# A change to a kernel

A Trainium2 kernel in raw Bass. Each change is traced through the code before it is run; then its result is given, and at the end why.

## The inputs

From the reference program:

~~~python
kernel_name = 'mk_prb_d1_jaxref_r8_47442a'
_drawn_inputs = setup_inputs
def setup_inputs(seed: int=0):
    np.random.seed(seed)
    _w = jnp.asarray
    def _L0_attn_setup():
        import jax, jax.numpy as jnp
        import numpy as np
        B, N, D_MODEL, H = (4, 256, 128, 16)
        key = jax.random.key(seed)
        k1, k2, k3 = jax.random.split(key, 3)
        x = jax.random.normal(k1, (B, N, D_MODEL), dtype=jnp.float32)
        Wqkv = jax.random.normal(k2, (3 * D_MODEL, D_MODEL), dtype=jnp.float32) * 0.02
        bqkv = jnp.zeros((3 * D_MODEL,), dtype=jnp.float32)
        Wo = jax.random.normal(k3, (D_MODEL, D_MODEL), dtype=jnp.float32) * 0.02
        bo = jnp.zeros((D_MODEL,), dtype=jnp.float32)
        return {'x': x, 'Wqkv': Wqkv, 'bqkv': bqkv, 'Wo': Wo, 'bo': bo}
    _L0_attn_in = _L0_attn_setup()
    def _L0_ffn_setup():
        import jax, jax.numpy as jnp
        import numpy as np
        B, S, E, H, NE, TOP_K = (4, 256, 128, 256, 8, 2)
        key = jax.random.key(seed)
        ks = jax.random.split(key, 5)
        s = 0.02
        return {'x': jax.random.normal(ks[0], (B, S, E), jnp.float32), 'w1': jax.random.normal(ks[1], (NE, E, H), jnp.float32) * s, 'b1': jnp.zeros((NE, H), jnp.float32), 'w2': jax.random.normal(ks[2], (NE, H, H), jnp.float32) * s, 'b2': jnp.zeros((NE, H), jnp.float32), 'w3': jax.random.normal(ks[3], (NE, H, E), jnp.float32) * s, 'b3': jnp.zeros((NE, E), jnp.float32), 'gate_w': jax.random.normal(ks[4], (E, NE), jnp.float32) * s, 'gate_b': jnp.zeros((NE,), jnp.float32)}
    _L0_ffn_in = _L0_ffn_setup()
    _d = {'L0_attn_x': _L0_attn_in['x'], 'L0_attn_Wqkv': _L0_attn_in['Wqkv'], 'L0_attn_bqkv': _L0_attn_in['bqkv'], 'L0_attn_Wo': _L0_attn_in['Wo'], 'L0_attn_bo': _L0_attn_in['bo'], 'L0_ffn_w1': _L0_ffn_in['w1'], 'L0_ffn_b1': _L0_ffn_in['b1'], 'L0_ffn_w2': _L0_ffn_in['w2'], 'L0_ffn_b2': _L0_ffn_in['b2'], 'L0_ffn_w3': _L0_ffn_in['w3'], 'L0_ffn_b3': _L0_ffn_in['b3'], 'L0_ffn_gate_w': _L0_ffn_in['gate_w'], 'L0_ffn_gate_b': _L0_ffn_in['gate_b']}
    _x0 = _d['L0_attn_x']
    _d['L0_attn_x'] = jax.random.normal(jax.random.fold_in(jax.random.key(seed), 1), (16, 512, 128), dtype=_x0.dtype)
    del _x0
    return _d
def setup_inputs(seed=0):
    import zlib
    import numpy as np
    out = dict(_drawn_inputs(seed))
    spreads = {'L0_attn_bqkv': (0.0, 0.357),
     'L0_attn_bo': (0.0, 0.1),
     'L0_ffn_b1': (0.0, 0.8),
     'L0_ffn_b2': (0.0, 0.8),
     'L0_ffn_b3': (0.0, 0.334),
     'L0_ffn_gate_b': (0.0, 0.474)}
    factors = {'L0_attn_Wqkv': 8.0,
     'L0_ffn_w1': 8.0,
     'L0_ffn_w2': 8.0,
     'L0_ffn_w3': 8.0,
     'L0_ffn_gate_w': 2.89}
    for name, (base, spread) in spreads.items():
        noise = np.random.default_rng([zlib.crc32(name.encode()), seed]).standard_normal(out[name].shape)
        drawn = base * np.exp(spread * noise) if base else spread * noise
        out[name] = jnp.asarray(drawn.astype(out[name].dtype))
    for name, factor in factors.items():
        out[name] = (out[name] * factor).astype(out[name].dtype)
    return out
~~~

## The kernel

This version passes the check below. Parts that the changes do not touch are left out, as marked.

~~~python
import concourse.bass as bass
from concourse import mybir
from contextlib import ExitStack
F32, BF16, I32, U32 = mybir.dt.float32, mybir.dt.bfloat16, mybir.dt.int32, mybir.dt.uint32
ALU, ACT, AX = mybir.AluOpType, mybir.ActivationFunctionType, mybir.AxisListType
P = 128
HEADS, HD = 16, 8
NB, SEQ, D = 16, 512, 128
CH = SEQ // P
TILES = NB * CH
NE, HID = 8, 256
SPLITS = 3
STACK = SPLITS * SPLITS * HD
SROWS = STACK + SPLITS
QUAD = 4
UNITS = HEADS // QUAD * CH
VW = 9 * HEADS + 24
SLOT = 256
ETILES = 72
WCOLS = HID + 2 * HID + 2 * D + D + 4
W2AT, W3AT, B3AT, BIAT = HID, 3 * HID, 3 * HID + 2 * D, 3 * HID + 3 * D
MOE0, MOE1, PER = 4, 10, 12
assert (MOE1 - MOE0) * PER == ETILES and ETILES * SLOT >= 2 * NB * SEQ + NE * (SLOT - 1)
EPS = 1e-5
SCALE = 1.0 / float(HD) ** 0.5
def build_block_kernel(nc, x, wq, wk, wv, wo, bq, bk, bv, bo, gate_w, gate_b, wall, ident, tri, iota, prio, out):
    with ExitStack() as ctx:
        def sb(name, shape, dt=F32):
            return ctx.enter_context(nc.sbuf_tensor(name, shape, dt))
        def sem(name):
            return ctx.enter_context(nc.semaphore(name))
        xn = sb("xn", [P, TILES, D])
        wq_s, wk_s, wv_s, wo_s = (sb(n, [P, P]) for n in ("wq_s", "wk_s", "wv_s", "wo_s"))
        bq_s, bk_s = sb("bq_s", [P, 1]), sb("bk_s", [P, 1])
        bv_s, bo_s = sb("bv_s", [P, D]), sb("bo_s", [P, D])
        gw_s, gb_s = sb("gw_s", [P, NE]), sb("gb_s", [P, NE])
        ident_s, ident_b = sb("ident_s", [P, P]), sb("ident_b", [P, P], BF16)
        prio_s, iota_s = sb("prio_s", [P, NE]), sb("iota_s", [P, ETILES])
        stats, small = sb("stats", [P, TILES, 6]), sb("small", [P, 6, TILES])
        gate1, gate2 = sb("gate1", [P, TILES]), sb("gate2", [P, TILES])
        slots = sb("slots", [P, 2, TILES], U32)
        etile = sb("etile", [P, ETILES], U32)
        xq_rows, xv_rows = sb("xq_rows", [P, CH, D]), sb("xv_rows", [P, CH, D])
        xqT, xvT = sb("xqT", [P, SEQ]), sb("xvT", [P, SEQ])
        qk_f, qk_r = sb("qk_f", [P, 2, SEQ]), sb("qk_r", [P, SEQ])
        parts = sb("parts", [P, 2, SPLITS, SEQ], BF16)
        qstack = [sb(f"qstack{i}", [P, HEADS, SEQ], BF16) for i in range(2)]
        kstack = [sb(f"kstack{i}", [P, HEADS, SEQ], BF16) for i in range(2)]
        v_s = [sb(f"v_s{i}", [P, CH, VW]) for i in range(2)]
        probs = sb("probs", [P, CH, QUAD, SEQ])
        mx, mr = sb("mx", [P, CH, HEADS]), sb("mr", [P, CH, HEADS])
# ... lines 52 to 59 left out
        xT = [sb(f"xT{i}", [P, SLOT]) for i in range(2)]
        h1, h2 = sb("h1", [P, 2, SLOT]), sb("h2", [P, 2, SLOT])
        ring = probs[:, :, :, :].rearrange("p a b c -> p (a b c)")
        def blocks(n, count):
            return ring[:, n * SEQ:(n + count) * SEQ]
        first_f = [qk_f] + [blocks(2 * g, 2).rearrange("p (s t) -> p s t", s=2) for g in range(2)]
        first_parts = [parts] + [blocks(4 + SPLITS * g, SPLITS).bitcast(BF16)
                                 .rearrange("p (s i t) -> p s i t", s=2, i=SPLITS) for g in range(2)]
        gate_xT = [blocks(10 + i, 1) for i in range(2)]
        flat = lambda a: a[:, :, :].rearrange("p c d -> p (c d)")
        wide = [w_e[i][:, k * SEQ:(k + 1) * SEQ] for i in range(3) for k in range(2)] + [flat(h2)]
        zeros = flat(h1)
        pair_b = flat(xs[0]).bitcast(BF16)
        tri_b, ones_b = flat(xs[1])[:, 0:64].bitcast(BF16), flat(xs[1])[:, 64:128].bitcast(BF16)
        tri_f = flat(xs[2])[:, 0:P]
        v3 = lambda a: a.rearrange("p (t e) -> p t e", e=NE)
        tok = lambda a: a[:, :, None].to_broadcast([P, TILES, NE])
        per_e = lambda a: a[:, None, :].to_broadcast([P, TILES, NE])
        col = [flat(ys[k // 4])[:, k % 4 * TILES:(k % 4 + 1) * TILES] for k in range(8)]
        logit, shifted, ex, w_gate = wide[0:4]
        picks, rank = wide[4:6], wide[6]
        counts, end, base = xT[0][:, 0:5 * NE], xT[1][:, 0:NE], xT[1][:, NE:2 * NE]
        gathered = [w_e[i][:, 0:2 * CH * D].rearrange("p (k d) -> p k d", d=D) for i in range(2)]
        outbuf = [w_e[2][:, i * CH * D:(i + 1) * CH * D].rearrange("p (c d) -> p c d", d=D) for i in range(2)]
        psS = ctx.enter_context(nc.psum_tensor("psS", [P, 4, 512], F32))
        psM = ctx.enter_context(nc.psum_tensor("psM", [P, 2, 512], F32))
        psV = ctx.enter_context(nc.psum_tensor("psV", [P, 512], F32))
        psX = ctx.enter_context(nc.psum_tensor("psX", [P, 512], F32))
        first_banks = [psM[:, 0, :], psM[:, 1, :], psX[:, :], psS[:, 3, :]]
        max_banks = first_banks[0:3]
        psMT = psX[:, 0:256].bitcast(BF16)
        stack_d = nc.dram_tensor("stack_rows", [2, 2, HEADS, STACK, SEQ], BF16, kind="Internal").ap()
        max_d = nc.dram_tensor("max_rows", [2, SPLITS * HEADS, SEQ], BF16, kind="Internal").ap()
        xs_d = nc.dram_tensor("slot_rows", [ETILES * SLOT, D], F32, kind="Internal").ap()
        ys_d = nc.dram_tensor("slot_outs", [ETILES * SLOT, D], F32, kind="Internal").ap()
        xs_v = xs_d.rearrange("(n p c) d -> n p (c d)", p=P, c=2)
        ys_v = ys_d.rearrange("(n p c) d -> n p (c d)", p=P, c=2)
        x_v = x.rearrange("b (p c) d -> b p (c d)", c=CH)
        out_v = out.rearrange("b (p c) d -> b p (c d)", c=CH)
        LN_GROUPS = 4
        s_const, s_zero, s_cst, s_zset = sem("s_const"), sem("s_zero"), sem("s_cst"), sem("s_zset")
        s_ones = sem("s_ones")
        ROWS = 16 * 2 * SPLITS
        CLEAR = 8 * P
        CONSTANTS = 16 * 14
        s_x = [sem(f"s_x{i}") for i in range(LN_GROUPS)]
        s_dve, s_pool = sem("s_dve"), sem("s_pool")
        s_var, s_sd = sem("s_var"), sem("s_sd")
        s_xn = sem("s_xn")
        s_gxt, s_gx, s_logit = sem("s_gxt"), sem("s_gx"), sem("s_logit")
        s_lread = sem("s_lread")
        s_gshift, s_gexp, s_gsum = sem("s_gshift"), sem("s_gexp"), sem("s_gsum")
        s_gdve, s_gpool = sem("s_gdve"), sem("s_gpool")
        s_etile = sem("s_etile")
        s_base = sem("s_base")
        s_pick, s_rank, s_ranked, s_slots = sem("s_pick"), sem("s_rank"), sem("s_ranked"), sem("s_slots")
        s_xqrow, s_xqt, s_xq = sem("s_xqrow"), sem("s_xqt"), sem("s_xq")
        s_xvrow, s_xvt, s_xv = sem("s_xvrow"), sem("s_xvt"), sem("s_xv")
        s_qp, s_kp, s_qf, s_kf = sem("s_qp"), sem("s_kp"), sem("s_qf"), sem("s_kf")
        s_part, s_rows = sem("s_part"), sem("s_rows")
        s_stack = [[sem(f"s_stack{i}{q}") for q in range(HEADS // QUAD)] for i in range(2)]
        s_vp, s_v = sem("s_vp"), sem("s_v")
        s_mxmm, s_mx, s_mp = sem("s_mxmm"), sem("s_mx"), sem("s_mp")
# ... lines 123 to 129 left out
        s_xs = [sem(f"s_xs{i}") for i in range(3)]
        s_yst = [sem(f"s_yst{i}") for i in range(3)]
        s_xt, s_xT, s_h1m, s_h1 = sem("s_xt"), sem("s_xT"), sem("s_h1m"), sem("s_h1")
        s_h2m, s_h2, s_ym, s_y = sem("s_h2m"), sem("s_h2"), sem("s_ym"), sem("s_y")
        s_gath = [sem(f"s_gath{i}") for i in range(2)]
        s_out = [sem(f"s_out{i}") for i in range(2)]
        AHEAD = 1
        s_half, s_comb = sem("s_half"), sem("s_comb")
        s_settled = sem("s_settled")
        MAX_UNITS = 15
        AUX = ["max_turn", "xv_turn", "pv_last", "xq_turn", "out0", "out1", "out2", "out3", "q_proj", "v_proj",
               "att_turn", "k_proj", "wo"]
        AUX_MOE = ["max_turn", "pv_last", "xq_turn", "xv_turn", "q_proj", "v_proj", "k_proj",
                   "out0", "out1", "out2", "out3", "att_turn", "wo"]
        def between(b, moe):
            if not moe:
                return [(a, None) for a in AUX if (has_qk(b) or a not in ("xq_turn", "q_proj", "k_proj"))
                        and (has_next(b) or a not in ("max_turn", "xv_turn", "v_proj"))]
            aux = [(a, None) for a in AUX_MOE]
# ... lines 149 to 158 left out
        def turned_out(c, moe):
            return (psV[:, :], psM[:, 1, :], psM[:, 0, :], psX[:, :])[c] if moe else psS[:, c, :]
        def settle(eng):
            eng.sem_inc(s_settled, 1)
        def has_qk(b):
            return not isinstance(b, int) or b + 3 < NB
        def has_next(b):
            return not isinstance(b, int) or b + 1 < NB
        COMBINED = {10: range(0, 3), 11: range(3, 6), 12: range(6, 8), 13: range(8, 10), 14: range(10, 12),
                    15: range(12, 15)}
        def combined(b):
            return COMBINED.get(b, range(0)) if isinstance(b, int) else range(0)
        def batches(eng, body, loop_first=True):
            if loop_first:
                with eng.Fori(0, MOE0 // 2) as i:
# ... lines 174 to 183 left out
        block = ctx.enter_context(nc.Block())
        @block.sync
        def _(sp):
            for dst, src in ((xn[:, 0:2 * CH, :].rearrange("p (b c) d -> p b (c d)", c=CH), x_v[0:2]),
                             (xn[:, 2 * CH:4 * CH, :].rearrange("p (b c) d -> p b (c d)", c=CH), x_v[2:4])):
                sp.dma_start(dst, src.rearrange("b p k -> p b k")).then_inc(s_x[0], 16)
            for dst, src in ((ident_s[:, :], ident), (wq_s[:, :], wq), (wk_s[:, :], wk), (wv_s[:, :], wv),
                             (wo_s[:, :], wo), (bq_s[:, :], bq), (bk_s[:, :], bk),
                             (bv_s[:, :], bv.partition_broadcast(P)), (bo_s[:, :], bo.partition_broadcast(P)),
                             (gw_s[:, :], gate_w), (gb_s[:, :], gate_b.partition_broadcast(P)),
                             (prio_s[:, :], prio.partition_broadcast(P)), (iota_s[:, :], iota.partition_broadcast(P)),
                             (tri_f, tri)):
                sp.dma_start(dst, src).then_inc(s_const, 16)
            for b in range(4, NB, 2):
                sp.dma_start(xn[:, CH * b:CH * (b + 2), :].rearrange("p (b c) d -> p b (c d)", c=CH),
                             x_v[b:b + 2].rearrange("b p k -> p b k")).then_inc(s_x[b // 4], 16)
            def clear(first, last):
                for r in range(first * CLEAR, last * CLEAR, CLEAR):
                    sp.dma_start(xs_d[r:r + CLEAR, :].rearrange("(p r) d -> p (r d)", p=P)
                                 .rearrange("p (i k) -> p i k", i=2),
                                 zeros[:, None, :].to_broadcast([P, 2, SEQ])).then_inc(s_zero, 16)
            def write_rows(g, pair, par, parts=parts):
                sp.wait_ge(s_part, 8 * (g + 1))
                settle(sp)
                if not isinstance(g, int) or g >= 2:
                    for q in range(HEADS // QUAD):
                        sp.wait_ge(s_stack[par][q], 32 * pair)
                for i in range(SPLITS):
                    for side in range(2):
# ... lines 213 to 217 left out
            def read_rows(par, q):
                for side, stack in ((0, qstack), (1, kstack)):
                    sp.dma_start(stack[par][0:STACK, QUAD * q:QUAD * (q + 1), :],
                                 stack_d[side, par, QUAD * q:QUAD * (q + 1)].rearrange("h r t -> r h t")).then_inc(s_stack[par][q], 16)
            def write_max(g, par):
                sp.wait_ge(s_mT, g + 1)
                sp.dma_start(max_d[par], mT[:, :]).then_inc(s_mw, 16)
            def read_max(g, par):
                sp.wait_ge(s_mw, 16 * (g + 1))
                sp.dma_start(qstack[par][STACK:SROWS, :, :],
                             max_d[par].rearrange("(s h) t -> s h t", s=SPLITS)).then_inc(s_mrow, 16)
            def expert_of(n):
                return sp.value_load(etile[0:1, bass.ds(n, 1)], min_val=0, max_val=NE - 1)
            def load_weights(e, t):
                sp.dma_start(w_e[t % 3][:, :], wall[bass.ds(e, 1)].rearrange("e p n -> (e p) n")) \
                    .then_inc(s_w[t % 3], 16)
            def load_rows(n, t):
                sp.dma_start(xs[t % 3][:, :, :].rearrange("p c d -> p (c d)"),
                             xs_v[bass.ds(n, 1)].rearrange("n p k -> (n p) k")).then_inc(s_xs[t % 3], 16)
# ... lines 237 to 299 left out
            def store_out(g):
                sp.wait_ge(s_comb, g + 1)
                sp.dma_start(out_v[g], outbuf[g % 2].rearrange("p c d -> p (c d)")).then_inc(s_out[g % 2], 16)
# ... lines 303 to 307 left out
        def _(pool):
# ... lines 309 to 326 left out
            def link(ins):
                done[0] += 1
                ins.then_inc(s_pool, 1)
                pool.wait_ge(s_pool, done[0])
            def over_experts(dst, src, last=link):
                four = flat(ys[2])[:, 0:4 * TILES].rearrange("p (t e) -> p t e", e=4)
                two = flat(xs[2])[:, P:P + 2 * TILES].rearrange("p (t e) -> p t e", e=2)
                link(pool.tensor_tensor(four, src[:, :, 0:4], src[:, :, 4:8], ALU.add))
                link(pool.tensor_tensor(two, four[:, :, 0:2], four[:, :, 2:4], ALU.add))
                last(pool.tensor_tensor(dst[:, :, None], two[:, :, 0:1], two[:, :, 1:2], ALU.add))
            def route():
                w, tmp = w_gate, wide[1]
                pool.wait_ge(s_gdve, 1)
                pool.tensor_tensor(v3(shifted), v3(logit), tok(col[0]), ALU.subtract).then_inc(s_gshift, 1)
                pool.wait_ge(s_gexp, 1)
                over_experts(col[1], v3(ex), lambda ins: ins.then_inc(s_gsum, 1))
                pool.wait_ge(s_gdve, 2)
                pool.tensor_tensor(v3(w), v3(ex), tok(col[2]), ALU.mult).then_inc(s_gpool, 1)
                for k in range(2):
                    pool.wait_ge(s_gdve, 3 + 2 * k)
                    pool.tensor_tensor(v3(rank), v3(rank), per_e(prio_s[:, :]), ALU.mult).then_inc(s_gpool, 1)
                    pool.wait_ge(s_gdve, 4 + 2 * k)
                    if k == 0:
                        link(pool.tensor_tensor(w, w, picks[0], ALU.subtract))
                        pool.tensor_tensor(w, w, picks[0], ALU.subtract).then_inc(s_gpool, 1)
                pool.tensor_tensor(pair_b, picks[0], picks[1], ALU.add).then_inc(s_pick, 1)
                in_tile, total = wide[0:2]
                pool.wait_ge(s_ranked, 3)
                a, b_, n = wide[2], wide[3], 1
                while n < TILES:
                    link(pool.tensor_scalar(b_[:, 0:n * NE], a[:, 0:n * NE], 1.0, 0.0, ALU.mult, ALU.add))
                    link(pool.tensor_tensor(b_[:, n * NE:], a[:, n * NE:], a[:, :-n * NE], ALU.add))
                    a, b_, n = b_, a, 2 * n
                link(pool.tensor_tensor(rank, a, total, ALU.subtract))
                link(pool.tensor_tensor(rank, rank, in_tile, ALU.add))
                pool.wait_ge(s_base, 1)
                link(pool.tensor_tensor(v3(rank), v3(rank), per_e(base), ALU.add))
                for k in range(2):
                    link(pool.tensor_tensor(tmp, picks[k], rank, ALU.mult))
                    over_experts(col[4 + k], v3(tmp))
                    ins = pool.tensor_scalar(slots[:, k, :], col[4 + k], 1.0, 0.0, ALU.mult, ALU.add)
                    if k == 0:
                        link(ins)
                ins.then_inc(s_slots, 1)
            def scatter(g):
                for t in range(CH * g, CH * (g + 1)):
                    for k in range(2):
                        pool.indirect_dma_start(
                            out=xs_d, out_offset=bass.IndirectOffsetOnAxis(ap=slots[:, k, t:t + 1], axis=0),
                            in_=xn[:, t, :], in_offset=None).then_inc(s_scat, 16)
            def gather(g):
                if g >= 2:
                    pool.wait_ge(s_comb, g - 1)
                for k in range(2):
                    for c in range(CH):
                        t = CH * g + c
                        pool.indirect_dma_start(
                            out=gathered[g % 2][:, CH * k + c, :], out_offset=None, in_=ys_d,
                            in_offset=bass.IndirectOffsetOnAxis(ap=slots[:, k, t:t + 1], axis=0)) \
                            .then_inc(s_gath[g % 2], 16)
# ... lines 387 to 389 left out
            pool.wait_ge(s_ones, 1)
            pool.memset(kstack[0][64:96, :, :], 1.0).then_inc(s_ones, 1)
            pool.wait_ge(s_ones, 2)
            for g in range(3):
                split(g, first_f[g], first_parts[g], True)
                if g == 0:
                    pool.memset(kstack[1][64:96, :, :], 1.0).then_inc(s_ones, 1)
                    pool.wait_ge(s_ones, 3)
                    pool.memset(v_s[1][:, :, :], 1.0).then_inc(s_ones, 1)
                    pool.wait_ge(s_ones, 4)
            def body(b, i, par, moe):
                if isinstance(b, int) and b < MOE0:
                    if b == 0:
                        route()
                        pool.wait_ge(s_slots, 1)
                        pool.wait_ge(s_zero, 16 * ETILES * SLOT // CLEAR)
                        pool.wait_ge(s_xn, LN_GROUPS)
                    else:
                        pool.wait_ge(s_res, AHEAD + b)
                    for g in range(4 * b, 4 * b + 4):
                        scatter(g)
                for g in combined(b):
                    if g == 0:
                        for i in range(3):
                            pool.wait_ge(s_yst[i], 16 * AHEAD + 16 * ETILES // 3)
                    gather(g)
                pool.wait_ge(s_xres, 16 * (b + 1))
                pool.tensor_tensor(xres[:, :, :], xres[:, :, :], bo_s[:, None, :].to_broadcast([P, CH, D]),
                                   ALU.add).then_inc(s_xb, 1)
                if has_qk(b):
                    split(b + 3)
# ... lines 421 to 424 left out
        def _(act):
            def deviation(i):
                act.wait_ge(s_var, i + 1)
                t0, t1 = TILES // LN_GROUPS * i, TILES // LN_GROUPS * (i + 1)
                act.activation(small[:, 3, t0:t1], small[:, 2, t0:t1], ACT.Sqrt).then_inc(s_sd, 1)
            def step(kind, t, b):
                if kind == "pv_last":
                    act.wait_ge(s_pvu, UNITS * (b + 1))
                    act.activation(ot[:, 3, :], psV[:, :], ACT.Copy).then_inc(s_ot, 1)
                elif kind == "xq_turn":
                    act.wait_ge(s_xqt, b + 4)
                    act.activation(xqT[:, :], psX[:, :], ACT.Copy).then_inc(s_xq, 1)
                elif kind == "q_proj":
                    act.wait_ge(s_qp, b + 4)
                    act.wait_ge(s_part, 8 * (b + 3))
                    act.activation(qk_f[:, 0, :], psM[:, 1, :], ACT.Identity, bias=bq_s[:, 0:1]).then_inc(s_qf, 1)
                elif kind == "k_proj":
                    act.wait_ge(s_kp, b + 4)
                    act.activation(qk_f[:, 1, :], psX[:, :], ACT.Identity, bias=bk_s[:, 0:1]).then_inc(s_kf, 1)
                elif kind == "att_turn":
                    act.wait_ge(s_att, b + 1)
                    act.activation(attT[:, :], psV[:, :], ACT.Copy).then_inc(s_attT, 1)
                elif kind in ("up", "mid"):
                    n = PER * (b - MOE0) + t
                    mm, done, bank, dst, at = (s_h1m, s_h1, 0, h1, BIAT) if kind == "up" else \
                        (s_h2m, s_h2, 1, h2, BIAT + 2)
                    act.wait_ge(mm, n + 1)
                    for c in range(2):
                        act.activation(dst[:, c, :], psS[:, bank, c * SLOT:(c + 1) * SLOT], ACT.Gelu,
                                       bias=w_e[t % 3][:, at + c:at + c + 1]).then_inc(done, 1)
            act.wait_ge(s_const, CONSTANTS)
            deviation(0)
            for g in range(3):
                act.wait_ge(s_xqt, g + 1)
                if g == 1:
                    act.wait_ge(s_vp, 1)
                act.activation(xqT[:, :], psS[:, g, :], ACT.Copy).then_inc(s_xq, 1)
                act.wait_ge(s_qp, g + 1)
                act.activation(first_f[g][:, 0, :], psM[:, 1, :], ACT.Identity, bias=bq_s[:, 0:1]).then_inc(s_qf, 1)
                act.wait_ge(s_kp, g + 1)
                act.activation(first_f[g][:, 1, :], psX[:, :], ACT.Identity, bias=bk_s[:, 0:1]).then_inc(s_kf, 1)
            for g in range(NB):
                if g % 4 == 0 and g // 4 + 1 < LN_GROUPS:
                    deviation(g // 4 + 1)
                act.wait_ge(s_gxt, g + 1)
                if g >= 2:
                    act.wait_ge(s_logit, g - 1)
                act.activation(gate_xT[g % 2], psS[:, g % 3, :], ACT.Copy).then_inc(s_gx, 1)
            act.wait_ge(s_gshift, 1)
            act.activation(ex, shifted, ACT.Exp).then_inc(s_gexp, 1)
            act.wait_ge(s_rank, 1)
            for dst, i in ((wide[0], 0), (wide[1], 1), (wide[2], 1)):
                act.activation(dst, psM[:, i, :], ACT.Copy).then_inc(s_ranked, 1)
            act.wait_ge(s_logit, NB)
            act.wait_ge(s_rows, 3 * ROWS)
            def body(b, i, par, moe):
                for u in range(UNITS):
                    for half in range(2):
                        act.wait_ge(s_st, 2 * UNITS * b + 2 * u + half + 1)
                        if u >= CH and half == 0:
                            act.wait_ge(s_pvu, UNITS * b + u - CH + 1)
                        act.activation(probs[:, u % CH, 2 * half:2 * half + 2, :],
                                       psS[:, 2 * half:2 * half + 2, :], ACT.Exp, scale=SCALE).then_inc(s_exp, 1)
                    if u % CH == 0 and u:
                        q = u // CH - 1
                        act.wait_ge(s_pvu, UNITS * b + CH * (q + 1))
                        act.activation(ot[:, q, :], psV[:, :], ACT.Copy).then_inc(s_ot, 1)
                for kind, t in between(b, moe):
                    step(kind, t, b)
            batches(act, body)
        @block.tensor
        def _(pe):
            def turn_rows(dst, rows, done):
                for c in range(CH):
                    mm = pe.transpose(dst[:, c * P:(c + 1) * P], rows[:, c, :], ident_s[:, :])
                mm.then_inc(done, 1)
            def max_tiles(g, pair, par, first, last):
                for i in range(first, last):
                    h, c = i // CH, i % CH
                    if i % (QUAD * CH) == 0:
                        pe.wait_ge(s_stack[par][h // QUAD], 32 * (pair + 1))
                    if i >= 3:
                        pe.wait_ge(s_mx, 4 * HEADS * g + i - 2)
                    pe.matmul(max_banks[i % 3], qstack[par][0:STACK, h, c * P:(c + 1) * P],
                              kstack[par][0:STACK, h, :], start=True, stop=True).then_inc(s_mxmm, 1)
            def pv_unit(b, par, u):
                q, kc = u // CH, u % CH
# ... lines 512 to 523 left out
            def step(kind, t, b, par, moe=False):
# ... lines 525 to 530 left out
                elif kind == "xv_turn":
                    pe.wait_ge(s_xvrow, 16 * (b + 1))
                    pe.wait_ge(s_mx, 4 * HEADS * (b + 2))
                    turn_rows(psM[:, 0, :], xv_rows, s_xvt)
                elif kind == "max_turn":
# ... lines 536 to 540 left out
                elif kind == "q_proj":
                    pe.wait_ge(s_xq, b + 4)
                    pe.matmul(psM[:, 1, :], wq_s[:, :], xqT[:, :], start=True, stop=True).then_inc(s_qp, 1)
                elif kind == "k_proj":
                    pe.matmul(psX[:, :], wk_s[:, :], xqT[:, :], start=True, stop=True).then_inc(s_kp, 1)
                elif kind == "v_proj":
                    pe.wait_ge(s_xv, b + 2)
# ... lines 548 to 601 left out
                        if t:
                            pe.wait_ge(s_y, AHEAD + n)
                        for c in range(2):
                            for k in range(2):
                                at = W3AT + k * D
                                mm = pe.matmul(psS[:, 3, c * P:(c + 1) * P], h2[:, k, c * P:(c + 1) * P],
                                               w[:, at:at + D], start=(k == 0), stop=(k == 1))
                        mm.then_inc(s_ym, 1)
            pe.wait_ge(s_const, CONSTANTS)
            pe.sem_inc(s_xvt, AHEAD)
            pe.wait_ge(s_xn, 1)
            for g in range(3):
                turn_rows(psS[:, g, :], xn[:, CH * g:CH * (g + 1), :], s_xqt)
            for g in range(3):
                pe.wait_ge(s_xq, g + 1)
                if g:
                    pe.wait_ge(s_qf, g)
                pe.matmul(psM[:, 1, :], wq_s[:, :], xqT[:, :], start=True, stop=True).then_inc(s_qp, 1)
                if g:
                    pe.wait_ge(s_kf, g)
                pe.matmul(psX[:, :], wk_s[:, :], xqT[:, :], start=True, stop=True).then_inc(s_kp, 1)
                if g == 0:
                    for c in range(CH):
                        mm = pe.matmul(psM[:, 0, c * P:(c + 1) * P], xqT[:, c * P:(c + 1) * P], wv_s[:, :],
                                       start=True, stop=True)
                    mm.then_inc(s_vp, 1)
            def gate(g):
                if g < NB:
                    if g % 4 == 0:
                        pe.wait_ge(s_xn, g // 4 + 1)
                    if g >= 3:
                        pe.wait_ge(s_gx, g - 2)
                    turn_rows(psS[:, g % 3, :], xn[:, CH * g:CH * (g + 1), :], s_gxt)
                if g:
                    pe.wait_ge(s_gx, g)
                    for c in range(CH):
                        at = NE * (CH * (g - 1) + c)
                        mm = pe.matmul(psV[:, at:at + NE], gate_xT[(g - 1) % 2][:, c * P:(c + 1) * P], gw_s[:, :],
                                       start=True, stop=True)
                    mm.then_inc(s_logit, 1)
            pe.wait_ge(s_v, 1)
            pe.wait_ge(s_qf, 3)
            pe.wait_ge(s_kf, 3)
            before = NB // 2 + 1
            for g in range(before):
                gate(g)
            for h in range(HEADS):
                if before + h <= NB:
                    gate(before + h)
                if h % QUAD == 0:
                    pe.wait_ge(s_stack[0][h // QUAD], 32)
                for c in range(CH):
                    if h:
                        pe.wait_ge(s_mx, CH * (h - 1) + c + 1)
                    pe.matmul(first_banks[c], qstack[0][0:STACK, h, c * P:(c + 1) * P],
                              kstack[0][0:STACK, h, :], start=True, stop=True).then_inc(s_mxmm, 1)
            pe.wait_ge(s_lread, 1)
            pe.wait_ge(s_cst, 1)
            step("max_turn", None, -1, 1)
            pe.wait_ge(s_pick, 1)
            pe.wait_ge(s_mx, 4 * HEADS)
            for i, m in enumerate((tri_b, ones_b)):
                mm = pe.matmul(psM[:, i, :], m, pair_b, start=True, stop=True)
            mm.then_inc(s_rank, 1)
            pe.wait_ge(s_ranked, 3)
            pe.wait_ge(s_mT, 1)
            def body(b, i, par, moe):
                if moe:
                    pe.wait_ge(s_y, AHEAD + PER * (b - MOE0))
                elif isinstance(b, int):
                    pe.wait_ge(s_y, AHEAD + ETILES)
                pe.wait_ge(s_mrow, 16 * (b + 1))
                tiles = [min(4 * HEADS, 4 * HEADS * u // MAX_UNITS) for u in range(UNITS + 1)]
                for u in range(UNITS):
                    q, kc = u // CH, u % CH
                    cuts = [min(tiles[u] + n, tiles[u + 1]) for n in range(3)] + [tiles[u + 1]]
                    for half in range(2):
                        if u:
                            pe.wait_ge(s_exp, 2 * UNITS * b + 2 * u + half - 1)
                        for j in range(2 * half, 2 * half + 2):
                            h = QUAD * q + j
                            mm = pe.matmul(psS[:, j, :], kstack[par][0:SROWS, h, kc * P:(kc + 1) * P],
                                           qstack[par][0:SROWS, h, :], start=True, stop=True)
                        mm.then_inc(s_st, 1)
                        if u == 0 and half == 0:
                            pe.wait_ge(s_v, b + 1)
                            pe.wait_ge(s_qf, min(b + 3, NB) if isinstance(b, int) else b + 3)
                            pe.wait_ge(s_kf, min(b + 3, NB) if isinstance(b, int) else b + 3)
                        if has_next(b):
                            max_tiles(b + 1, i + (par + 1) // 2, 1 - par, cuts[half], cuts[half + 1])
                    if u:
                        pv_unit(b, par, u - 1)
                    if has_next(b):
                        max_tiles(b + 1, i + (par + 1) // 2, 1 - par, cuts[2], cuts[3])
                for kind, t in between(b, moe):
                    step(kind, t, b, par, moe)
            batches(pe, body)
        @block.vector
        def _(dve):
            done = [0]
            def link(ins):
                done[0] += 1
                ins.then_inc(s_dve, 1)
                dve.wait_ge(s_dve, done[0])
            dve.sem_inc(s_res, AHEAD)
# ... lines 707 to 710 left out
            def layer_norm(i):
                t0, t1 = TILES // LN_GROUPS * i, TILES // LN_GROUPS * (i + 1)
                dve.wait_ge(s_x[i], 16 * 2)
                for t in range(t0, t1):
                    ins = dve.bn_stats(stats[:, t, :], xn[:, t, :])
                link(ins)
                st = stats[:, t0:t1, :]
                mean, tmp, var, sd, rstd, sq = (small[:, k, t0:t1] for k in range(6))
                dve.tensor_tensor(sq, st[:, :, 1], st[:, :, 4], ALU.subtract)
                dve.tensor_tensor(tmp, st[:, :, 2], st[:, :, 5], ALU.add)
                link(dve.tensor_tensor(mean, st[:, :, 1], st[:, :, 4], ALU.add))
                dve.tensor_scalar(mean, mean, 0.5, None, ALU.mult)
                link(dve.tensor_tensor(sq, sq, sq, ALU.mult))
                link(dve.tensor_scalar(sq, sq, 0.25, EPS, ALU.mult, ALU.add))
                dve.scalar_tensor_tensor(out=var, in0=tmp, scalar=1.0 / D, in1=sq, op0=ALU.mult,
                                         op1=ALU.add).then_inc(s_var, 1)
                dve.wait_ge(s_sd, i + 1)
                link(dve.reciprocal(rstd, sd))
                for t in range(t0, t1):
                    ins = dve.tensor_scalar(xn[:, t, :], xn[:, t, :], small[:, 0, t:t + 1], small[:, 4, t:t + 1],
                                            ALU.subtract, ALU.mult)
                ins.then_inc(s_xn, 1)
            def max_unit(g, h, banks=max_banks):
                for c in range(CH):
                    dve.wait_ge(s_mxmm, 4 * HEADS * g + CH * h + c + 1)
                    dve.reduce_max(mx[:, c, h:h + 1], banks[(CH * h + c) % len(banks)], AX.X).then_inc(s_mx, 1)
            def split_max(g):
                part = [mparts[:, :, HEADS * i:HEADS * (i + 1)] for i in range(SPLITS)]
                dve.wait_ge(s_mx, 4 * HEADS * (g + 1))
                dve.tensor_scalar(part[0], mx[:, :, :], -1.0, None, ALU.mult).then_inc(s_mp, 1)
                dve.wait_ge(s_mp, 4 * g + 1)
                dve.scalar_tensor_tensor(out=mr[:, :, :], in0=mx[:, :, :], scalar=-1.0, in1=part[0], op0=ALU.mult,
                                         op1=ALU.subtract).then_inc(s_mp, 1)
                dve.wait_ge(s_mp, 4 * g + 2)
                dve.tensor_copy(part[1], mr[:, :, :]).then_inc(s_mp, 1)
                dve.wait_ge(s_mp, 4 * g + 3)
                dve.tensor_tensor(part[2], mr[:, :, :], part[1], ALU.subtract).then_inc(s_mp, 1)
            def step(kind, t, b, par, moe=False):
                if kind == "xv_turn":
                    dve.wait_ge(s_xvt, b + 2)
                    dve.tensor_copy(xvT[:, :], psM[:, 0, :]).then_inc(s_xv, 1)
                elif kind == "max_turn":
                    dve.wait_ge(s_mt, b + 2)
                    if not (isinstance(b, int) and b < 0):
                        dve.wait_ge(s_mw, 16 * (b + 1))
                    dve.tensor_copy(mT[:, :], psMT[0:SPLITS * HEADS, :]).then_inc(s_mT, 1)
                elif kind == "v_proj":
                    dve.wait_ge(s_vp, b + 2)
                    v = v_s[1 - par][:, :, 0:9 * HEADS].rearrange("p c (h e) -> p c h e", e=9)[:, :, :, 0:HD]
                    dve.tensor_tensor(v, psM[:, 0, :].rearrange("p (c h e) -> p c h e", c=CH, e=HD),
                                      bv_s[:, None, :].to_broadcast([P, CH, D])
                                      .rearrange("p c (h e) -> p c h e", e=HD), ALU.add).then_inc(s_v, 1)
                elif kind in ("out0", "out1", "out2", "out3"):
                    c = int(kind[3])
                    src = turned_out(c, moe).rearrange("p (h e) -> p h e", e=32)
                    dve.wait_ge(s_outt, CH * b + c + 1)
                    dve.reciprocal(rden[:, c, :], src[:, :, HD]).then_inc(s_rd, 1)
                    dve.wait_ge(s_rd, CH * b + c + 1)
                    dve.tensor_tensor(att[:, c, :].rearrange("p (h e) -> p h e", e=HD), src[:, :, 0:HD],
                                      rden[:, c, :, None].to_broadcast([P, HEADS, HD]), ALU.mult).then_inc(s_norm, 1)
                elif kind == "wo":
                    dve.wait_ge(s_wo, b + 1)
                    dve.wait_ge(s_xb, b + 1)
                    if not (isinstance(b, int) and b >= MOE0):
                        scattered(b)
                    dve.tensor_tensor(xn[:, bass.ds(CH * b, CH), :], psV[:, :].rearrange("p (c d) -> p c d", d=D),
                                      xres[:, :, :], ALU.add).then_inc(s_res, 1)
                elif kind == "slot_turn":
                    n = PER * (b - MOE0) + t
                    dve.wait_ge(s_xt, n + 1)
                    dve.tensor_copy(xT[t % 2][:, :], psS[:, 2, 0:SLOT]).then_inc(s_xT, 1)
                elif kind == "down":
                    n = PER * (b - MOE0) + t
                    dve.wait_ge(s_ym, n + 1)
                    dve.wait_ge(s_yst[t % 3], 16 * AHEAD + 16 * (PER // 3 * (b - MOE0) + t // 3))
                    w = w_e[t % 3][:, B3AT:B3AT + D]
                    dve.tensor_tensor(ys[t % 3][:, :, :], psS[:, 3, 0:2 * D].rearrange("p (c d) -> p c d", d=D),
                                      w[:, None, :].to_broadcast([P, 2, D]), ALU.add).then_inc(s_y, 1)
            def scattered(b):
                if is_moe[0]:
                    dve.wait_ge(s_scat, 2 * 16 * TILES)
                else:
                    dve.wait_ge(s_scat, 2 * 16 * 4 * CH * (b + 1))
            is_moe = [False]
            ROUTED = (8, 10, 11, 12, 13, 15)
            def route(n):
                if n == 0:
                    dve.wait_ge(s_logit, NB)
                    dve.tensor_tensor(v3(logit), v3(psV[:, :]), per_e(gb_s[:, :]), ALU.add).then_inc(s_lread, 1)
                    dve.wait_ge(s_lread, 1)
                    dve.tensor_reduce(col[0], v3(logit), AX.X, ALU.max).then_inc(s_gdve, 1)
                elif n == 1:
                    dve.wait_ge(s_gsum, 1)
                    dve.reciprocal(col[2], col[1]).then_inc(s_gdve, 1)
                else:
                    k = n // 2 - 1
                    gate = (gate1, gate2)[k]
                    dve.wait_ge(s_gpool, n - 1)
                    if n % 2 == 0:
                        link(dve.tensor_reduce(gate[:, :], v3(w_gate), AX.X, ALU.max))
                        dve.tensor_tensor(v3(rank), v3(w_gate), tok(gate[:, :]), ALU.is_equal).then_inc(s_gdve, 1)
                    else:
                        link(dve.tensor_reduce(col[3], v3(rank), AX.X, ALU.max))
                        dve.tensor_tensor(v3(picks[k]), v3(rank), tok(col[3]), ALU.is_equal).then_inc(s_gdve, 1)
            def place_experts():
                dve.wait_ge(s_ranked, 2)
# ... lines 817 to 830 left out
                link(dve.tensor_tensor(base, end, counts[:, 0:NE], ALU.subtract))
                dve.tensor_scalar(base, base, float(SLOT), None, ALU.mult).then_inc(s_base, 1)
                c = stats[:, :, :].rearrange("p t k -> p (t k)")
                for t0 in range(0, ETILES, ETILES // 2):
# ... lines 835 to 840 left out
                    if t0 == 0:
                        link(ins)
                ins.then_inc(s_etile, 1)
            def combine(g):
                if g >= 2:
# ... lines 846 to 848 left out
                for k, gate in enumerate((gate1, gate2)):
                    for c in range(CH):
                        t = CH * g + c
                        before = xn[:, t, :] if k == 0 else outbuf[g % 2][:, c, :]
                        ins = dve.scalar_tensor_tensor(
                            out=outbuf[g % 2][:, c, :], in0=gathered[g % 2][:, CH * k + c, :],
                            scalar=gate[:, t:t + 1], in1=before, op0=ALU.mult, op1=ALU.add)
                    ins.then_inc((s_half, s_comb)[k], 1)
                    if k == 0:
                        dve.wait_ge(s_half, g + 1)
            layer_norm(0)
            dve.wait_ge(s_const, CONSTANTS)
            dve.tensor_copy(ident_b[:, :], ident_s[:, :])
            dve.tensor_copy(tri_b, tri_f)
            dve.memset(ones_b, 1.0).then_inc(s_cst, 1)
            dve.wait_ge(s_ones, 1)
            step("v_proj", None, -1, 1)
            for i in range(1, LN_GROUPS):
                layer_norm(i)
            for h in range(HEADS):
                max_unit(0, h, first_banks)
                if h in ROUTED:
                    route(ROUTED.index(h))
            split_max(0)
            step("max_turn", None, -1, 1)
            place_experts()
            dve.wait_ge(s_ones, 4)
            def body(b, i, par, moe):
                is_moe[0] = moe
                late = list(combined(b))
                for u in range(UNITS):
                    if has_next(b):
                        max_unit(b + 1, u)
                    if u in (5, 10) and late:
                        combine(late.pop(0))
                if has_next(b):
                    split_max(b + 1)
                for kind, t in between(b, moe):
                    step(kind, t, b, par, moe)
                    if kind == "out3" and late:
                        combine(late.pop(0))
            batches(dve, body)
            combine(NB - 1)
def kernel(**inputs):
# ... lines 893 to 907 left out
        b2.reshape(NE, 2, P).transpose(0, 2, 1)], axis=2)
# ... lines 909 to 919 left out
    args = [nc.dram_tensor(f"in_{n}", a.shape, F32, kind="ExternalInput").ap() for n, a in arrays.items()]
    out = nc.dram_tensor("out", x.shape, F32, kind="ExternalOutput").ap()
# ... lines 922 to 925 left out
~~~

## The check

Each version is built for the chip and then run in the instruction-level simulator with its race detector on. The run must end, and the outputs must be finite and agree with the reference within bounds. A version can fail by a data race, a semaphore race, a deadlock, NaN or inf, wrong values, a read of memory that it has not written, or a refusal by the build. The simulator fills memory that was never written with NaN and refuses most reads of bytes that still belong to an earlier tile. The race detector takes semaphore waits and drains, with what follows from them, as order. Queue order serves between TensorE's matmuls and transposes, except in the row-tile case below; on another engine it does not order a compute instruction's write after an earlier compute instruction's read, whatever the distance. It also counts as data races, when nothing orders them, two engines on one PSUM bank and 32-partition quadrant, reads included; two matmuls from different row tiles of one tiling mode into one bank and quadrant; and two Pool instructions in which different Q7 cores both read or both write the same 16 partitions, the cores being counted from each operand's start partition. A wait on an engine's compute instruction covers its earlier compute instructions. Most reads of SBUF or PSUM bytes last written under another tensor's name are refused, padding included.

## Change 1, to the kernel above

~~~diff
--- before.py
+++ after.py
@@ -33,7 +33,7 @@
         wq_s, wk_s, wv_s, wo_s = (sb(n, [P, P]) for n in ("wq_s", "wk_s", "wv_s", "wo_s"))
         bq_s, bk_s = sb("bq_s", [P, 1]), sb("bk_s", [P, 1])
         bv_s, bo_s = sb("bv_s", [P, D]), sb("bo_s", [P, D])
-        gw_s, gb_s = sb("gw_s", [P, NE]), sb("gb_s", [P, NE])
+        gw_s, gb_s = sb("gw_s", [P, 32]), sb("gb_s", [P, NE])
         ident_s, ident_b = sb("ident_s", [P, P]), sb("ident_b", [P, P], BF16)
         prio_s, iota_s = sb("prio_s", [P, NE]), sb("iota_s", [P, ETILES])
         stats, small = sb("stats", [P, TILES, 6]), sb("small", [P, 6, TILES])
@@ -66,6 +66,7 @@
         first_parts = [parts] + [blocks(4 + SPLITS * g, SPLITS).bitcast(BF16)
                                  .rearrange("p (s i t) -> p s i t", s=2, i=SPLITS) for g in range(2)]
         gate_xT = [blocks(10 + i, 1) for i in range(2)]
+        gate_T = [blocks(12 + i, 1) for i in range(2)]
         flat = lambda a: a[:, :, :].rearrange("p c d -> p (c d)")
         wide = [w_e[i][:, k * SEQ:(k + 1) * SEQ] for i in range(3) for k in range(2)] + [flat(h2)]
         zeros = flat(h1)
@@ -85,8 +86,7 @@
         psM = ctx.enter_context(nc.psum_tensor("psM", [P, 2, 512], F32))
         psV = ctx.enter_context(nc.psum_tensor("psV", [P, 512], F32))
         psX = ctx.enter_context(nc.psum_tensor("psX", [P, 512], F32))
-        first_banks = [psM[:, 0, :], psM[:, 1, :], psX[:, :], psS[:, 3, :]]
-        max_banks = first_banks[0:3]
+        max_banks = [psM[:, 0, :], psM[:, 1, :], psX[:, :]]
         psMT = psX[:, 0:256].bitcast(BF16)
         stack_d = nc.dram_tensor("stack_rows", [2, 2, HEADS, STACK, SEQ], BF16, kind="Internal").ap()
         max_d = nc.dram_tensor("max_rows", [2, SPLITS * HEADS, SEQ], BF16, kind="Internal").ap()
@@ -98,6 +98,7 @@
         out_v = out.rearrange("b (p c) d -> b p (c d)", c=CH)
         LN_GROUPS = 4
         s_const, s_zero, s_cst, s_zset = sem("s_const"), sem("s_zero"), sem("s_cst"), sem("s_zset")
+        s_gpad = sem("s_gpad")
         s_ones = sem("s_ones")
         ROWS = 16 * 2 * SPLITS
         CLEAR = 8 * P
@@ -107,7 +108,7 @@
         s_var, s_sd = sem("s_var"), sem("s_sd")
         s_xn = sem("s_xn")
         s_gxt, s_gx, s_logit = sem("s_gxt"), sem("s_gx"), sem("s_logit")
-        s_lread = sem("s_lread")
+        s_lt, s_ltt, s_lread = sem("s_lt"), sem("s_ltt"), sem("s_lread")
         s_gshift, s_gexp, s_gsum = sem("s_gshift"), sem("s_gexp"), sem("s_gsum")
         s_gdve, s_gpool = sem("s_gdve"), sem("s_gpool")
         s_etile = sem("s_etile")
@@ -136,6 +137,7 @@
         AHEAD = 1
         s_half, s_comb = sem("s_half"), sem("s_comb")
         s_settled = sem("s_settled")
+        GATES_FIRST = 9
         MAX_UNITS = 15
         AUX = ["max_turn", "xv_turn", "pv_last", "xq_turn", "out0", "out1", "out2", "out3", "q_proj", "v_proj",
                "att_turn", "k_proj", "wo"]
@@ -190,7 +192,7 @@
             for dst, src in ((ident_s[:, :], ident), (wq_s[:, :], wq), (wk_s[:, :], wk), (wv_s[:, :], wv),
                              (wo_s[:, :], wo), (bq_s[:, :], bq), (bk_s[:, :], bk),
                              (bv_s[:, :], bv.partition_broadcast(P)), (bo_s[:, :], bo.partition_broadcast(P)),
-                             (gw_s[:, :], gate_w), (gb_s[:, :], gate_b.partition_broadcast(P)),
+                             (gw_s[:, 0:NE], gate_w), (gb_s[:, :], gate_b.partition_broadcast(P)),
                              (prio_s[:, :], prio.partition_broadcast(P)), (iota_s[:, :], iota.partition_broadcast(P)),
                              (tri_f, tri)):
                 sp.dma_start(dst, src).then_inc(s_const, 16)
@@ -453,6 +455,11 @@
                         act.activation(dst[:, c, :], psS[:, bank, c * SLOT:(c + 1) * SLOT], ACT.Gelu,
                                        bias=w_e[t % 3][:, at + c:at + c + 1]).then_inc(done, 1)
             act.wait_ge(s_const, CONSTANTS)
+            def gate_out(i):
+                act.wait_ge(s_logit, 4 * (i + 1))
+                if i >= 2:
+                    act.wait_ge(s_ltt, i - 1)
+                act.activation(gate_T[i % 2], psV[:, :], ACT.Copy).then_inc(s_lt, 1)
             deviation(0)
             for g in range(3):
                 act.wait_ge(s_xqt, g + 1)
@@ -470,12 +477,15 @@
                 if g >= 2:
                     act.wait_ge(s_logit, g - 1)
                 act.activation(gate_xT[g % 2], psS[:, g % 3, :], ACT.Copy).then_inc(s_gx, 1)
+                if g % 4 == 0 and g:
+                    gate_out(g // 4 - 1)
+            gate_out(NB // 4 - 1)
             act.wait_ge(s_gshift, 1)
             act.activation(ex, shifted, ACT.Exp).then_inc(s_gexp, 1)
             act.wait_ge(s_rank, 1)
             for dst, i in ((wide[0], 0), (wide[1], 1), (wide[2], 1)):
                 act.activation(dst, psM[:, i, :], ACT.Copy).then_inc(s_ranked, 1)
-            act.wait_ge(s_logit, NB)
+            act.wait_ge(s_ltt, NB // 4)
             act.wait_ge(s_rows, 3 * ROWS)
             def body(b, i, par, moe):
                 for u in range(UNITS):
@@ -608,6 +618,7 @@
                                                w[:, at:at + D], start=(k == 0), stop=(k == 1))
                         mm.then_inc(s_ym, 1)
             pe.wait_ge(s_const, CONSTANTS)
+            pe.wait_ge(s_gpad, 1)
             pe.sem_inc(s_xvt, AHEAD)
             pe.wait_ge(s_xn, 1)
             for g in range(3):
@@ -632,30 +643,31 @@
                     if g >= 3:
                         pe.wait_ge(s_gx, g - 2)
                     turn_rows(psS[:, g % 3, :], xn[:, CH * g:CH * (g + 1), :], s_gxt)
-                if g:
+                if g and g <= NB:
+                    j, four = (g - 1) % 4, (g - 1) // 4
                     pe.wait_ge(s_gx, g)
+                    if j == 0 and four:
+                        pe.wait_ge(s_lt, four)
+                    pe.matmul(psV[32 * j:32 * (j + 1), :], gw_s[:, :], gate_xT[(g - 1) % 2], start=True, stop=True,
+                              tile_position=(0, 32 * j)).then_inc(s_logit, 1)
+                if g > 4 and g % 4 == 1:
+                    four = g // 4 - 1
+                    pe.wait_ge(s_lt, four + 1)
+                    if four:
+                        pe.wait_ge(s_lread, four)
                     for c in range(CH):
-                        at = NE * (CH * (g - 1) + c)
-                        mm = pe.matmul(psV[:, at:at + NE], gate_xT[(g - 1) % 2][:, c * P:(c + 1) * P], gw_s[:, :],
-                                       start=True, stop=True)
-                    mm.then_inc(s_logit, 1)
+                        mm = pe.transpose(psS[:, 3, c * P:(c + 1) * P], gate_T[four % 2][:, c * P:(c + 1) * P],
+                                          ident_s[:, :])
+                    mm.then_inc(s_ltt, 1)
             pe.wait_ge(s_v, 1)
             pe.wait_ge(s_qf, 3)
             pe.wait_ge(s_kf, 3)
-            before = NB // 2 + 1
-            for g in range(before):
+            for g in range(GATES_FIRST):
                 gate(g)
             for h in range(HEADS):
-                if before + h <= NB:
-                    gate(before + h)
-                if h % QUAD == 0:
-                    pe.wait_ge(s_stack[0][h // QUAD], 32)
-                for c in range(CH):
-                    if h:
-                        pe.wait_ge(s_mx, CH * (h - 1) + c + 1)
-                    pe.matmul(first_banks[c], qstack[0][0:STACK, h, c * P:(c + 1) * P],
-                              kstack[0][0:STACK, h, :], start=True, stop=True).then_inc(s_mxmm, 1)
-            pe.wait_ge(s_lread, 1)
+                gate(GATES_FIRST + h)
+                max_tiles(0, 0, 0, CH * h, CH * (h + 1))
+            pe.wait_ge(s_lread, NB // 4)
             pe.wait_ge(s_cst, 1)
             step("max_turn", None, -1, 1)
             pe.wait_ge(s_pick, 1)
@@ -730,10 +742,10 @@
                     ins = dve.tensor_scalar(xn[:, t, :], xn[:, t, :], small[:, 0, t:t + 1], small[:, 4, t:t + 1],
                                             ALU.subtract, ALU.mult)
                 ins.then_inc(s_xn, 1)
-            def max_unit(g, h, banks=max_banks):
+            def max_unit(g, h):
                 for c in range(CH):
                     dve.wait_ge(s_mxmm, 4 * HEADS * g + CH * h + c + 1)
-                    dve.reduce_max(mx[:, c, h:h + 1], banks[(CH * h + c) % len(banks)], AX.X).then_inc(s_mx, 1)
+                    dve.reduce_max(mx[:, c, h:h + 1], max_banks[(CH * h + c) % 3], AX.X).then_inc(s_mx, 1)
             def split_max(g):
                 part = [mparts[:, :, HEADS * i:HEADS * (i + 1)] for i in range(SPLITS)]
                 dve.wait_ge(s_mx, 4 * HEADS * (g + 1))
@@ -792,12 +804,17 @@
                 else:
                     dve.wait_ge(s_scat, 2 * 16 * 4 * CH * (b + 1))
             is_moe = [False]
+            def read_logits(i):
+                dve.wait_ge(s_ltt, i + 1)
+                for j in range(4):
+                    dst = logit[:, NE * CH * (4 * i + j):NE * CH * (4 * i + j + 1)].rearrange("p (c e) -> p c e", e=NE)
+                    src = psS[:, 3, :].rearrange("p (c j e) -> p j c e", c=CH, j=4)[:, j, :, 0:NE]
+                    ins = dve.tensor_tensor(dst, src, gb_s[:, None, :].to_broadcast([P, CH, NE]), ALU.add)
+                ins.then_inc(s_lread, 1)
             ROUTED = (8, 10, 11, 12, 13, 15)
             def route(n):
                 if n == 0:
-                    dve.wait_ge(s_logit, NB)
-                    dve.tensor_tensor(v3(logit), v3(psV[:, :]), per_e(gb_s[:, :]), ALU.add).then_inc(s_lread, 1)
-                    dve.wait_ge(s_lread, 1)
+                    dve.wait_ge(s_lread, NB // 4)
                     dve.tensor_reduce(col[0], v3(logit), AX.X, ALU.max).then_inc(s_gdve, 1)
                 elif n == 1:
                     dve.wait_ge(s_gsum, 1)
@@ -856,6 +873,7 @@
                     ins.then_inc((s_half, s_comb)[k], 1)
                     if k == 0:
                         dve.wait_ge(s_half, g + 1)
+            dve.memset(gw_s[:, NE:32], 0.0).then_inc(s_gpad, 1)
             layer_norm(0)
             dve.wait_ge(s_const, CONSTANTS)
             dve.tensor_copy(ident_b[:, :], ident_s[:, :])
@@ -865,8 +883,13 @@
             step("v_proj", None, -1, 1)
             for i in range(1, LN_GROUPS):
                 layer_norm(i)
+            for i in range(NB // 4):
+                if 4 * i + 5 < GATES_FIRST:
+                    read_logits(i)
             for h in range(HEADS):
-                max_unit(0, h, first_banks)
+                max_unit(0, h)
+                if (h + GATES_FIRST) % 4 == 1 and h + GATES_FIRST <= NB + 1:
+                    read_logits((h + GATES_FIRST) // 4 - 1)
                 if h in ROUTED:
                     route(ROUTED.index(h))
             split_max(0)
~~~

### Trace

1. Hunks in order.
 - `gw_s` goes from 8 to 32 columns (96 bytes more per partition).
 - `gate_T` is added: ring blocks 12 and 13 of `probs`.
 - `first_banks` is removed; `max_banks` holds three banks: psM 0, psM 1, psX.
 - New semaphores `s_gpad`, `s_lt`, `s_ltt`; new constant `GATES_FIRST = 9`.
 - The gate weight DMA writes `gw_s[:, 0:NE]`.
 - ACT: `gate_out(i)` copies psV to `gate_T[i % 2]`; the wait before `body` moves from `s_logit` to `s_ltt`.
 - PE: waits on `s_gpad`; `gate` writes column tiles of psV and then transposes into psS bank 3; the head loop calls `gate` and `max_tiles`; the wait on `s_lread` becomes NB // 4.
 - DVE: `max_unit` loses its banks argument; `read_logits` is added with its call sites; `route(0)` waits on `s_lread`; a memset of `gw_s[:, NE:32]` is added.

2. Ring storage. `probs` has CH * QUAD = 16 blocks of 512 fp32. `first_f` takes 0 to 3, `first_parts` takes 4 to 9, `gate_xT` takes 10 and 11, and `gate_T` takes 12 and 13. No other printed prologue user overlaps the new blocks. ACT fills each block whole before PE reads it, behind `s_lt`. The total SBUF sum cannot be formed because some allocations are left out, and the growth is 96 bytes.

3. Padding of `gw_s`. Could PE read columns 8 to 31 unwritten? `dve.memset(gw_s[:, NE:32], 0.0).then_inc(s_gpad, 1)` writes them and `pe.wait_ge(s_gpad, 1)` precedes every matmul. The DMA writes columns 0 to 7 only, which are disjoint, and is covered by `s_const`. Closed.

4. The gate matmul. The stationary operand is `gw_s` [128, 32], the moving operand is [128, 512] fp32, and the output is `psV[32j:32j+32, :]`, one full bank on one quadrant. The Trainium skill's TensorE page requires the column tile to match the output's start partition, at 0, 32, 64 or 96; `tile_position=(0, 32 * j)` does. Row tile 0 is common to all four. Each starts and stops its own group in its own quadrant, so no accumulation is disturbed.

5. Layout. After four gates, psV row 32j+e holds expert e of group 4i+j, with columns being tokens. The transpose of column block c gives psS bank 3 column c*128 + 32j + e. `read_logits` views it as `(c j e)` with e = 32 and takes `[:, j, :, 0:NE]` into logit columns 32*(4i+j) onwards, NE per c. For i=1, j=2 that is 192 to 223, which is tiles 24 to 27, or group 6. The values agree.

6. First gate trips. Gates 0 to 4 give `s_logit` 1 to 4. ACT at g=4 raises `s_gx` to 5, then `gate_out(0)` needs `s_logit` 4, which gate(4) supplies after waiting only for `s_gx` 4. `s_lt` becomes 1. gate(5) needs `s_gx` 5 and, with j=0 and four=1, `s_lt` 1 before overwriting psV. Then g % 4 == 1 gives four=0: it waits for `s_lt` 1, transposes, and `s_ltt` becomes 1. No PSUM conflict between ACT's psV read and PE's write remains.

7. Middle trip. gate(9) runs at h=0: `s_lt` 2 comes from `gate_out(1)` at ACT g=8, after `s_logit` 8 from gate(8). For the transposes, four=1 and `s_lread` 1 is required. DVE calls `read_logits(0)` before its head loop, because 4*0+5 = 5 < 9, while i=1 gives 9 < 9, false. DVE waits for `s_ltt` 1 from gate(5). Bank 3 is then free. At h=0 DVE does `max_unit(0, 0)` and `read_logits(1)`; PE has issued gate(9) before the tiles of h=0, so there is no cycle here.

8. Next trips. gate(13) at h=4 needs `s_lt` 3 (`gate_out(2)`, needing `s_logit` 12 and `s_ltt` 1) and `s_lread` 2. Both arrive. gate(16) at h=7 makes `s_logit` 16. gate(17) at h=8 skips its first two branches and takes `g % 4 == 1` with four = 3: `s_lt` 4 from `gate_out(3)`, `s_lread` 3 from DVE at h=4. `s_ltt` becomes 4. DVE at h=8 has h+9 = 17 <= 17 and runs `read_logits(3)`, then `route(0)` with `s_lread` 4.

9. Three max banks. `max_tiles(0, 0, 0, 4h, 4h+4)` waits for `s_stack[0][h // 4]` at 32 and, from i=3, for `s_mx` at i-2, so tile i-3 has been read from bank i % 3. DVE uses `max_banks[(CH * h + c) % 3]`, the same bank. First uses are covered by the waits on `s_v` 1, `s_qf` 3 and `s_kf` 3. Closed.

10. Last trips. What does `gate` do beyond 17? The removed block had `if before + h <= NB`; the new loop calls `gate(GATES_FIRST + h)` for all 16 heads, so g runs to 24. For g = 18, 19, 20 all three conditions are false and nothing is issued. At h = 12, g = 21: `g < NB` is false and `g and g <= NB` is false, but `g > 4 and g % 4 == 1` is true since 21 = 4*5 + 1. Then four = 21 // 4 - 1 = 4, and PE issues `pe.wait_ge(s_lt, 5)`.

11. Who can raise `s_lt` to 5? Its sole increment is in `gate_out`, called at ACT g = 4, 8, 12 and once after the loop: four increments. The name is new in this diff, so no left-out line raises it. PE therefore stops at h = 12, before max tile 48. The `s_lread` wait for 4 that follows would be satisfiable; the `s_lt` wait is not.

12. Consequence. DVE waits in `max_unit(0, 12)` for `s_mxmm` 49, which never comes, while PE has issued 48. ACT reaches `s_rank` 1 at the latest, which PE raises only after its head loop. Nothing frees PE.

13. ACT's handover of `probs`: `s_ltt` 4 follows the last gate matmul and transpose in PE order, so with the wait on `s_rows` for 3 * ROWS behind it, writing `probs` in `body` would be ordered. That part closes, although it is not reached.

14. Weighing. Buffers, banks and layout hold in the printed lines, and no race was found before the stop. The wait for `s_lt` 5 against a maximum of 4 occurs on every schedule, so the forecast is a deadlock in the prologue at head 12.

Verdict before the run: it deadlocks (chance of passing: 2 in 100).

### Result

The version deadlocked.

~~~text
DeadlockException: Deadlock detected!
simulate(): machine quiescent with 32 timeline(s) still parked — deadlock:
  core 0 I-142: parked on SemWait { wait: SyncWait { sync_type: semaphore, id: 158, ant_name: Some("s_mT"), wait_mode: sem_ge_imm, wait_value: Some(1), wait_reg: None }, receive_overhead_ns: 0 }
  core 0 I-1454: parked on SemWait { wait: SyncWait { sync_type: semaphore, id: 124, ant_name: Some("s_gdve"), wait_mode: sem_ge_imm, wait_value: Some(4), wait_reg: None }, receive_overhead_ns: 35 }
  core 0 I-2686: parked on SemWait { wait: SyncWait { sync_type: semaphore, id: 129, ant_name: Some("s_rank"), wait_mode: sem_ge_imm, wait_value: Some(1), wait_reg: None }, receive_overhead_ns: 8 }
[cut]
~~~

## Trying a fix

Steps 10 and 11 found this fault. The cut message fits: Pool waits for `s_gdve` 4, raised only after head 12's maximum; ACT waits for `s_rank` 1 and SP for `s_mT` 1, both behind the stopped head loop. The loop's call needs the bound already in `read_logits`' call.

~~~diff
--- before.py
+++ after.py
@@ -666,5 +666,6 @@
                 gate(g)
             for h in range(HEADS):
-                gate(GATES_FIRST + h)
+                if GATES_FIRST + h <= NB + 1:
+                    gate(GATES_FIRST + h)
                 max_tiles(0, 0, 0, CH * h, CH * (h + 1))
             pe.wait_ge(s_lread, NB // 4)
~~~

The last call is now `gate(17)` at head 8. It issues the fourth set of transposes, so `s_lt`, `s_ltt` and `s_lread` all end at 4, as their waits require. No storage or instruction is added. The remaining risk is a fault that the stop hid: the routing after head 12, psS bank 3 passing to `body`, or ACT's reuse of `probs`. The waits on `s_lread` 4, `s_ltt` 4 and `s_rows` 3 * ROWS order both handovers, so a pass is expected. Chance of passing: 90 in 100.

The patched version passed the check.

The run confirms that bounding the call ends the deadlock and that nothing the stop had hidden fails the check: routing, psS bank 3 and the reuse of `probs` all hold; the patched version was not run on a chip. The patch cures the fault and gives up nothing: the dropped calls issued nothing useful, and `gate(17)`, which the last transposes need, still runs. The printed lines show no second place to mend.

## Why change 1 failed

The deciding rule, that a wait above every possible increment never ends, follows from the code. Before the change, `if before + h <= NB` stopped g at 16, so beyond its `if g < NB` the helper `gate` needed no upper bound of its own. A chip would hang too (not run): the Trainium skill's page on debugging hangs names unsatisfiable semaphore waits as a cause.

The trace in hindsight. The verdict before the run was right. Steps 10 and 11 decided it, and step 12 rightly placed the stops of ACT and DVE.

Step 6 is false in a detail: gate(4) raises `s_logit` to 4 "after waiting only for `s_gx` 4". It also waits for `s_xn` 2 (`g // 4 + 1`) and `s_gx` 2 (`g - 2`); neither blocks for ever, so the conclusion stands.

The space sum left open in step 2 is settled as far as the build goes, since the simulator ran. The patched version's pass bears out the trace's judgement of buffers, banks and layout, which the first run could not reach in full.

To carry over. When a rewritten loop drops the bound on a helper's argument, run the helper by hand for every value past the old bound, and compare each semaphore wait it can reach with the total number of increments.
